# A change to a kernel

A Trainium2 kernel in Tile. Each change is traced through the code before it is run; then its result is given, and at the end why.

## The inputs

The reference program's inputs, by name, type and shape:

~~~text
x: float32 [6250, 256]
src: int32 [100000]
dst: int32 [100000]
edge_type_8: int32 [100000]
L0_gnn_W1: float32 [8, 256, 256]
L0_gnn_Wroot1: float32 [256, 256]
L0_gnn_b1: float32 [256]
L0_gnn_W2: float32 [8, 256, 256]
L0_gnn_Wroot2: float32 [256, 256]
L0_gnn_b2: float32 [256]
L0_ffn_Wg: float32 [256, 8]
L0_ffn_bg: float32 [8]
L0_ffn_W1: float32 [8, 256, 1024]
L0_ffn_b1: float32 [8, 1024]
L0_ffn_W2: float32 [8, 1024, 256]
L0_ffn_b2: float32 [8, 256]
~~~

## The kernel

This version passes the check below. Parts that the changes do not touch are left out, as marked.

~~~python
import math
from contextlib import ExitStack
import concourse.bass as bass
import concourse.tile as tile
from concourse import mybir
from concourse._compat import with_exitstack
from concourse.masks import make_identity
F32 = mybir.dt.float32
F16 = mybir.dt.float16
BF16 = mybir.dt.bfloat16
I32 = mybir.dt.int32
AF = mybir.ActivationFunctionType
OP = mybir.AluOpType
AX = mybir.AxisListType
ET = mybir.EngineType
PSUM = bass.MemoryType.PSUM
DRAM = bass.MemoryType.DRAM
P = 128
# ... lines 19 to 40 left out
def _list_offset(nc, pool, pos, cols, n_tiles, name):
    pi = pool.tile([P, cols], I32, name=f"{name}_pi")
    nc.vector.tensor_copy(pi, pos)
    lo = pool.tile([P, cols], I32, name=f"{name}_lo")
    nc.vector.tensor_scalar(lo, pi, P - 1, None, op0=OP.bitwise_and)
    nc.vector.tensor_scalar(pi, pi, 7, None, op0=OP.logical_shift_right)
    off = pool.tile([P, cols], I32, name=f"{name}_off")
    nc.vector.scalar_tensor_tensor(off, lo, float(n_tiles), pi, op0=OP.mult, op1=OP.add)
# ... lines 49 to 54 left out
def _plan(N, E, R):
    T = -(-E // P)
    def windows(ts, n):
        mid = n // 2
        lo, hi = [0] * n, [-(1 << 30)] * n
        for t in ts:
            for k in range(n + 1):
                i0, i1 = t * P, max(0, t + k - mid) * P
                mean = N * (i1 * i1 - i0 * i0) / (E * E)
                sd = 2 * N * i0 / (E * E) * math.sqrt(abs(i1 - i0)) + 0.004 * abs(mean)
                if k < n:
                    lo[k] = min(lo[k] if t != ts[0] else 1 << 30, math.floor(mean - Z * sd) - (k < mid))
                if k:
                    hi[k - 1] = max(hi[k - 1], math.ceil(mean + Z * sd) + (1 if k <= mid else 2))
        shift = -min(lo)
        w = [(a + shift, b + shift) for a, b in zip(lo, hi)]
        return shift, w, max(b for _, b in w)
    NB = -(-N // P)
    mid = max(0, round((N / 4 - P / 2) / P))
    split = round(T * math.sqrt((mid + 0.5) * P / N))
    regions = []
    t = 0
    while t < T:
# ... lines 78 to 83 left out
        regions.append((t, n, ng, shift, w, width))
        t += n * ng
    groups = []
    for r, (t0, n, ng, *_) in enumerate(regions):
        for g in range(ng):
            groups.append((t0 + g * n, n, r))
    NG = len(groups)
    up = [g for g in range(NG) if groups[g][0] < split]
    down = list(range(NG - 1, len(up) - 1, -1))
    size = [sum(groups[g][1] for g in s) for s in (up, down)]
    seq, at, n = [], [0, 0], [0, 0]
    while len(seq) < NG:
        s = int(n[1] * (size[0] - EARLY) < n[0] * size[1])
        if at[s] == len((up, down)[s]):
            s = 1 - s
        g = (up, down)[s][at[s]]
        seq.append(g)
        at[s] += 1
        n[s] += groups[g][1]
    step = {g: q for q, g in enumerate(seq)}
    whole = []
    for b in range(NB):
        if b == mid:
            whole.append(NG - 1)
            continue
        p = math.sqrt((b + 1 if b < mid else b) * P / N)
        dev = Z * math.sqrt(E * p * (1 - p)) + 1
        t = int(min(E - 1, E * p + dev) // P) if b < mid else int((E * p - dev) // P)
        whole.append(step[next(g for g, (t0, n, _) in enumerate(groups) if t0 + n > t)])
    bounds = []
    for g in range(NG):
        taken = [b for b in range(NB) if whole[b] + TAKE < step[g]]
        if g < len(up):
            c = sum(b < mid for b in taken)
            bounds.append((c, min(c + RB, mid + 1)))
        else:
            c = NB - sum(b > mid for b in taken)
            bounds.append((max(c - RB, mid), c))
    return T, regions, groups, seq, len(up), mid, whole, bounds
@with_exitstack
def kernel_body(
    ctx: ExitStack,
    tc: tile.TileContext,
    x: bass.AP,
    src: bass.AP,
    dst: bass.AP,
    etype: bass.AP,
    gW1: bass.AP,
    gR1: bass.AP,
    gb1: bass.AP,
    gW2: bass.AP,
    gR2: bass.AP,
    gb2: bass.AP,
    Wg: bass.AP,
    bg: bass.AP,
    fW1: bass.AP,
    fb1: bass.AP,
    fW2: bass.AP,
    fb2: bass.AP,
    out: bass.AP,
):
    nc = tc.nc
    N, D = x.shape
    E = src.shape[0]
    R = gW1.shape[0]
    X = fW1.shape[0]
    H = fW1.shape[2]
    KD = D // P
    KH = H // P
    NB = -(-N // P)
    LAST = N - (NB - 1) * P
    assert D == 2 * P and R == 8 and X == 8 and H % 512 == 0 and N * R < 65535
    EC = E // P
    ER = E - EC * P
    C = EC + (1 if ER else 0)
    NT = EC + NB
    TK = 2 * P
# ... lines 161 to 167 stand in the diff
    EPS = 1e-5
    S3 = 3 * D
    const = ctx.enter_context(tc.tile_pool(name="const", bufs=1))
    dram = ctx.enter_context(tc.tile_pool(name="dram", bufs=1, space=DRAM))
    def rows(i):
        return P if i < NB - 1 else LAST
    ident = const.tile([P, P], F32, name="ident")
    make_identity(nc, ident)
    ones = const.tile([P, P], F32, name="ones")
    nc.vector.memset(ones, 1.0)
    ones16 = const.tile([P, P], BF16, name="ones16")
    nc.vector.memset(ones16, 1.0)
    eps = const.tile([P, 1], F32, name="eps")
    nc.vector.memset(eps, EPS)
# ... lines 182 to 189 left out
    nc.vector.tensor_scalar(upper, iota_n, pcol, None, op0=OP.is_gt)
    bias1 = const.tile([P, D], F32, name="bias1")
    nc.scalar.dma_start(bias1, gb1.partition_broadcast(P))
    bias2 = const.tile([P, D], F32, name="bias2")
    nc.scalar.dma_start(bias2, gb2.partition_broadcast(P))
    wg = const.tile([P, KD, X], F32, name="wg")
    nc.scalar.dma_start(wg, Wg.rearrange("(k p) e -> p k e", p=P))
    bgb = const.tile([P, X], F32, name="bgb")
    nc.scalar.dma_start(bgb, bg.partition_broadcast(P))
    lg = const.tile([P, 2 * BG, X], F32, name="lg")
    nc.gpsimd.memset(lg, 0.0)
    b1c = const.tile([P, X, KH], F32, name="b1c")
# ... lines 202 to 204 left out
    nc.vector.tensor_scalar(rev, iota_t[:, :X], -1.0, float(X), op0=OP.mult, op1=OP.add)
    valid = const.tile([P, 1], F32, name="valid")
    nc.vector.tensor_scalar(valid, pcol, float(LAST), None, op0=OP.is_lt)
# ... lines 208 to 210 left out
    nc.vector.tensor_scalar(cum, iota_t[0:1, :X], float(CAP), None, op0=OP.mult)
    flag = const.tile([1, 1], I32, name="flag")
    elist = dram.tile([P * NT, 1], I32, name="elist")
    table = [dram.tile([N * R + 1, D], F32, name=f"table{k}") for k in range(2)]
    xs = [dram.tile([N, S3], BF16, name=f"xs{k}") for k in range(2)]
    xnd = dram.tile([N + 1, D + X], F32, name="xnd")
    tlist = dram.tile([X * CAP + X * TK, 1], I32, name="tlist")
    psum = None
    def indices(row, t, n, engine, last):
        _, got = nc.values_load_multi_w_load_instructions(
            row[0:1, t : t + n], engines=[engine], min_val=0, max_val=last,
            skip_runtime_bounds_check_because=REASON)
        return got
    def statistics(mv, a, n, pool):
        st = pool.tile([P, nc.vector.BN_STATS_DIM], F32, name="ln_st", bufs=3)
        nc.vector.bn_stats(st[:n], a)
        nc.vector.bn_aggr(mv[:n], st[:n])
    def normalise(o, a, n, pool):
# ... lines 229 to 231 left out
        nc.scalar.activation(rs[:n], mv[:n, 1:2], AF.Sqrt, bias=eps[:n], scale=1.0)
        nc.vector.reciprocal(rs[:n], rs[:n])
        nc.vector.tensor_scalar(o, a, mv[:n, 0:1], rs[:n], op0=OP.subtract, op1=OP.mult)
    def transposed(a, n, pool):
        pt = psum.tile([P, KD, P], F32, name="pt", tag=TT, bufs=TR)
        for k in range(KD):
            nc.tensor.transpose(pt[:, k, :n], a[:n, k * P : (k + 1) * P], ident[:n, :n])
        t = pool.tile([P, KD, P], F32, name="tT", bufs=2)
        nc.scalar.copy(t[:, :, :n], pt[:, :, :n])
        return t
    def gate(i, xT, n):
# ... lines 243 to 256 stand in the diff
    fast = ctx.enter_context(ExitStack())
    fl = fast.enter_context(tc.tile_pool(name="fl", bufs=1))
    idx = fl.tile([P, T], I32, name="idx")
    rel = fl.tile([P, T], F32, name="rel")
# ... lines 261 to 272 stand in the diff
        t4 = pool.tile([P, BG, 2, X], F32, name="rt4", tag="cn", bufs=1)
        eq = t4[:, :m, 0, :]
        revb = rev[:, None, :].to_broadcast([P, m, X])
        for s in range(2):
            nc.vector.tensor_reduce(top[:, s, :m], l, AX.X, OP.max)
            nc.vector.tensor_tensor(eq, l, top[:, s, :m, None].to_broadcast([P, m, X]), OP.is_equal)
            nc.vector.tensor_tensor(eq, eq, revb, OP.mult)
            nc.vector.tensor_reduce(first[:, :m], eq, AX.X, OP.max)
            nc.vector.tensor_tensor(oh[:, :m, s, :], revb, first[:, :m, None].to_broadcast([P, m, X]), OP.is_equal)
            if s == 0:
                nc.vector.scalar_tensor_tensor(l, oh[:, :m, 0, :], -3.0e38, l, op0=OP.mult, op1=OP.add)
        for j, b in enumerate(bs):
            if rows(b) < P:
                nc.vector.tensor_scalar(oh[:, j], oh[:, j], valid, None, op0=OP.mult)
        tw = pool.tile([P, BG, 2], F32, name="rtw", bufs=1)
        nc.vector.tensor_tensor(top[:, 1, :m], top[:, 1, :m], top[:, 0, :m], OP.subtract)
        nc.scalar.activation(top[:, 1, :m], top[:, 1, :m], AF.Exp)
        pp = psum.tile([P, 512], F32, name="rpp", tag=tag, bufs=bufs)
# ... lines 291 to 296 stand in the diff
                             skip_group_check=True)
        nc.vector.tensor_scalar(top[:, 0, :m], top[:, 1, :m], 1.0, None, op0=OP.add)
        nc.vector.reciprocal(tw[:, :m, 0], top[:, 0, :m])
        nc.vector.tensor_tensor(tw[:, :m, 1], top[:, 1, :m], tw[:, :m, 0], OP.mult)
        nc.vector.tensor_tensor(t4[:, :m], oh[:, :m], tw[:, :m, :, None].to_broadcast([P, m, 2, X]), OP.mult)
        wd = pool.tile([P, BG, X], F32, name="rwd", bufs=2)
        nc.vector.tensor_tensor(wd[:, :m], t4[:, :m, 0, :], t4[:, :m, 1, :], OP.add)
        nc.vector.tensor_tensor(t4[:, :m], oh[:, :m], pos[:, :m], OP.mult)
        rank = pool.tile([P, BG, 2], F32, name="rrank", bufs=2)
        nc.vector.tensor_reduce(rank[:, :m], t4[:, :m], AX.X, OP.add)
        num = pool.tile([P, BG, 2, X], BF16, name="rnum", bufs=2)
        nc.vector.tensor_scalar(num[:, :m], oh[:, :m], pcol1, None, op0=OP.mult)
        at = pool.tile([1, BG, X], I32, name="rat", bufs=2)
        for j in range(m):
# ... lines 311 to 317 stand in the diff
        col = pool.tile([P, 2, P], BF16, name="rcol", tag="hb", bufs=1)
        pl = psum.tile([P, 512], F32, name="rpl", tag=tag, bufs=bufs)
# ... lines 320 to 336 stand in the diff
    def load_gnn_weights(W, root, pool, queue):
        w = pool.tile([P, KD, R + 1, D], F32, name="gw", bufs=1)
        for k in range(KD):
            queue.dma_start(w[:, k, :R, :], W[:, k * P : (k + 1) * P, :].rearrange("r p e -> p r e"))
            queue.dma_start(w[:, k, R, :], root[k * P : (k + 1) * P, :])
        return w
    mvs = fl.tile([P, NB, 2], F32, name="mvs")
    rs = fl.tile([P, NB], F32, name="rs")
    nmr = fl.tile([P, NB], F32, name="nmr")
    with tc.tile_pool(name="prep", bufs=1, side="right") as pp, \
# ... lines 347 to 352 stand in the diff
            nc.gpsimd.memset(t[:, FC:, :], pad)
            nc.scalar.dma_start(t[:, :FC, :], a[: FC * P * P].rearrange("(c t p) -> t c p", c=FC, p=P))
            if EC > FC * P:
                nc.scalar.dma_start(t[: EC - FC * P, FC, :], a[FC * P * P : EC * P].rearrange("(t p) -> t p", p=P))
            if ER:
                nc.scalar.dma_start(t[EC - FC * P : EC - FC * P + 1, FC, :ER], a[EC * P :].rearrange("(o p) -> o p", o=1))
            raw[name] = t
        zrow = pp.tile([1, D + X], F32, name="zrow")
        nc.gpsimd.memset(zrow, 0.0)
        nc.scalar.dma_start(xnd[N : N + 1, :], zrow)
        b1r = pp.tile([X * KH, P], F32, name="b1r")
        nc.scalar.dma_start(b1r, fb1.rearrange("e (k p) -> (e k) p", p=P))
        pt = psum.tile([P, 512], F32, name="ptb", tag="tr", bufs=2)
        nc.tensor.transpose(pt[:, : X * KH], b1r, ident[: X * KH, : X * KH])
        nc.scalar.copy(b1c.rearrange("p e k -> p (e k)"), pt[:, : X * KH])
        CH = 6
        chunks = [(i, min(i + CH, NB - 1)) for i in range(0, NB - 1, CH)] + [(NB - 1, NB)]
        def in_dram(a, c):
            i0, i1 = c
            n = rows(i0)
            return a[i0 * P : i0 * P + (i1 - i0 - 1) * P + n, :].rearrange("(i p) d -> p i d", p=n)
        xts = []
        for c in chunks:
            xt = pp.tile([P, CH, D], F32, name="xt", bufs=len(chunks))
            nc.sync.dma_start(xt[: rows(c[0]), : c[1] - c[0]], in_dram(x, c))
            xts.append(xt)
        def stats_of(q):
            i0, i1 = chunks[q]
            n = rows(i0)
            for i in range(i0, i1):
                statistics(mvs[:, i, :], xts[q][:n, i - i0], n, pp)
            nc.scalar.activation(rs[:n, i0:i1], mvs[:n, i0:i1, 1], AF.Sqrt, bias=eps[:n], scale=1.0)
            nc.vector.reciprocal(rs[:n, i0:i1], rs[:n, i0:i1])
            nc.vector.scalar_tensor_tensor(nmr[:n, i0:i1], mvs[:n, i0:i1, 0], -1.0, rs[:n, i0:i1],
                                           op0=OP.mult, op1=OP.mult)
# ... lines 388 to 390 left out
        def split(q):
            i0, i1 = chunks[q]
            m, n = i1 - i0, rows(i0)
            xt = xts[q]
            xb = pp.tile([P, CH, 3, D], BF16, name="xb", bufs=3)
# ... lines 396 to 400 left out
        def edges():
            flat = []
            for name in ("dst", "et", "src"):
                f = pp.tile([P, NC, P], F32, name=f"f_{name}")
                nc.vector.tensor_copy(f, raw[name])
                o = idx if name == "src" else pp.tile([P, T], F32, name=f"t_{name}")
                for c0 in range(0, NC, 4):
                    pt = psum.tile([P, 4, P], F32, name="ptp", tag="tr", bufs=2)
# ... lines 409 to 412 left out
                flat.append(o)
            dd, ee, _ = flat
            tb = pp.tile([1, T], F32, name="tb")
            gb = pp.tile([1, NG], F32, name="gb")
            lo = pp.tile([P, T], F32, name="lo")
            hi = pp.tile([P, T], F32, name="hi")
            g0 = 0
            for t0, n, ng, shift, w, width in regions:
                f = dd[0:1, t0 : t0 + n * ng].rearrange("o (g n) -> o g n", n=n)[:, :, n // 2]
                nc.vector.tensor_scalar(gb[0:1, g0 : g0 + ng], f, float(-shift), None, op0=OP.add)
                nc.vector.tensor_copy(tb[0:1, t0 : t0 + n * ng].rearrange("o (g n) -> o g n", n=n),
                                      gb[0:1, g0 : g0 + ng, None].to_broadcast([1, ng, n]))
                for k, (a, b) in enumerate(w):
                    nc.gpsimd.memset(lo[:, t0 : t0 + n * ng].rearrange("p (g n) -> p g n", n=n)[:, :, k], float(a))
                    nc.gpsimd.memset(hi[:, t0 : t0 + n * ng].rearrange("p (g n) -> p g n", n=n)[:, :, k], float(b))
                g0 += ng
            lap = pp.tile([1, NG], F32, name="lap")
            nc.vector.tensor_scalar(lap, gb, 0.0, -1.0, op0=OP.is_ge, op1=OP.add)
            for m in range(RING, N, RING):
                nc.vector.scalar_tensor_tensor(lap, gb, float(m), lap, op0=OP.is_ge, op1=OP.add)
            nc.vector.scalar_tensor_tensor(lap, lap, float(-RING), gb, op0=OP.mult, op1=OP.add)
            nc.vector.tensor_copy(offs, lap)
            dlo = pp.tile([P, T], F32, name="dlo")
            dhi = pp.tile([P, T], F32, name="dhi")
            for o, k in ((dlo, 0), (dhi, 1)):
                g = 0
                while g < NG:
                    h = g
                    while h < NG and bounds[h][k] == bounds[g][k]:
                        h += 1
                    nc.gpsimd.memset(o[:, begin(g) : begin(h)], float(bounds[g][k] * P))
                    g = h
            drel = pp.tile([P, T], F32, name="drel")
            for c0 in range(0, T, 512):
                c1 = min(T, c0 + 512)
                pt = psum.tile([P, 512], F32, name="pbt", tag="tr", bufs=2)
                nc.tensor.matmul(pt[:, : c1 - c0], ones[0:1, :], tb[0:1, c0:c1], start=True, stop=True)
                nc.vector.tensor_tensor(drel[:, c0:c1], dd[:, c0:c1], pt[:, : c1 - c0], OP.subtract)
            nc.vector.scalar_tensor_tensor(rel, ee, float(WIN), drel, op0=OP.mult, op1=OP.add)
            ok = pp.tile([P, T], F32, name="ok")
            nc.vector.tensor_tensor(ok, drel, lo, OP.is_ge)
            nc.vector.tensor_tensor(lo, drel, hi, OP.is_lt)
            nc.vector.tensor_tensor(ok, ok, lo, OP.mult)
            for o, op in ((dlo, OP.is_ge), (dhi, OP.is_lt)):
                nc.vector.tensor_tensor(o, dd, o, op)
                nc.vector.tensor_tensor(ok, ok, o, OP.mult)
            if ER:
                nc.vector.scalar_tensor_tensor(ok[:, T - 1 : T], pcol, float(ER), ok[:, T - 1 : T],
                                               op0=OP.is_lt, op1=OP.mult)
            oks = pp.tile([P, 1], F32, name="oks")
            nc.vector.tensor_reduce(oks, ok, AX.X, OP.add)
            pt = psum.tile([P, 512], F32, name="pbt", tag="tr", bufs=2)
            nc.tensor.matmul(pt[0:1, 0:1], oks, ones[:, 0:1], start=True, stop=True)
            nc.vector.tensor_scalar(flag, pt[0:1, 0:1], float(E), None, op0=OP.is_ge)
        def begin(g):
            return groups[g][0] if g < NG else T
# ... lines 469 to 475 left out
    with tc.If(go == 1) as cmp:
        with ExitStack() as arm:
# ... lines 478 to 491 left out
            def layer(k):
# ... lines 493 to 495 left out
                def tiles_in(g):
                    t0, n, r = groups[g]
                    pg = psum.tile([P, nd, R, WIN], F32, name="pg", tag="pg", bufs=2)
                    wd = regions[r][5]
                    nc.scalar.copy(pg[:, :nd, :, :wd], zeros[:, None, None, :wd].to_broadcast([P, nd, R, wd]))
                    got = []
                    ohs = ap.tile([P, OHW], BF16, name="oh", bufs=3)
                    o0 = 0
                    for t in range(t0, t0 + n):
# ... lines 505 to 510 left out
                        oh = ohs[:m, o0 : o0 + (b - a) * R].rearrange("p (r d) -> p r d", r=R)
# ... lines 512 to 516 left out
                def sums(g):
                    pg, got = state[g]
                    for ge, oh, m, a, b in got:
                        for c in range(KD):
                            for s in range(3):
                                nc.tensor.matmul(pg[:, c, :, a:b], ge[:m, s, c, :], oh, start=False, stop=False,
                                                 skip_group_check=True)
                        if nd > KD:
                            nc.tensor.matmul(pg[:, KD, :, a:b], ones16[:m], oh, start=False, stop=False,
                                             skip_group_check=True)
                def add(g):
                    pg, _ = state.pop(g)
                    s, c = int(g >= UP), g // 4 * 4
                    if state.get(("at", s)) != c:
                        state["at", s] = c
                        state["offs", s] = indices(offs, c, min(4, NG - c), ET.DVE, RING - 1)
                    wd = regions[groups[g][2]][5]
                    slot = rings[s][:, :nd, :, bass.ds(state["offs", s][g - c], wd)]
                    nc.vector.tensor_tensor(slot, pg[:, :nd, :, :wd], slot, OP.add)
                def root(b):
                    n = rows(b)
# ... lines 538 to 548 left out
                def of(b):
# ... lines 550 to 560 left out
                def counts(b):
                    s0 = (b % RB) * P
                    if s0 == 0:
                        wrap(of(b))
                    if k == 0:
                        cn = ap.tile([R, P], F32, name="cn", bufs=1)
                        nc.sync.dma_start(cn, of(b)[0:1, KD, :, s0 : s0 + P])
                        state["cn", b] = cn
                def invert(b):
                    if k == 0:
                        pc = psum.tile([P, 512], F32, name="pc", tag="mm", bufs=MM)
                        nc.tensor.transpose(pc[:, :R], state.pop(("cn", b)), ident[:R, :R])
                        nc.vector.tensor_scalar(invs[:, b], pc[:, :R], 1.0, None, op0=OP.max)
                        nc.vector.reciprocal(invs[:, b], invs[:, b])
                def project(b):
                    n = rows(b)
                    xT = state.pop(("x", b))
                    s0 = (b % RB) * P
                    ring = of(b)
# ... lines 580 to 582 left out
                    for i in range(0, R + 1, 2):
                        pr = psum.tile([P, 2, D], F32, name="pr", tag="mm", bufs=MM)
                        for j, (r, chunks) in enumerate(lhs[i : i + 2]):
                            for c in range(KD):
                                nc.tensor.matmul(pr[:n, j], chunks[c], w[:, c, r, :], start=(c == 0), stop=(c == KD - 1))
                        for j, (r, _) in enumerate(lhs[i : i + 2]):
                            if r == R:
                                extra = bias1 if k == 0 else state.pop(("xb", b))
                                nc.vector.tensor_tensor(h[:n], pr[:n, j], extra[:n], OP.add)
                            else:
                                nc.vector.scalar_tensor_tensor(h[:n], pr[:n, j], invs[:n, b, r : r + 1], h[:n],
                                                               op0=OP.mult, op1=OP.add)
                    state["h", b] = h
                def clear(b):
                    s0 = (b % RB) * P
                    at = of(b)[:, :nd, :, s0 : s0 + P]
                    nc.scalar.copy(at, zeros[:, None, None, 0:1].to_broadcast([P, nd, R, P]))
                def finish(b):
                    n = rows(b)
                    h = state.pop(("h", b))
                    at = slice(b * P, b * P + n)
                    if k == 0:
# ... lines 605 to 611 left out
                        nc.sync.dma_start(xs[1][at, :], hb[:n].rearrange("p s d -> p (s d)"))
                        state["o", b] = h
                    else:
                        nc.sync.dma_start(out[at, :], h[:n])
                        xn = ap.tile([P, D], F32, name="r1", bufs=1)
                        normalise(xn[:n], h[:n], n, ap)
                        nc.sync.dma_start(xnd[at, :D], xn[:n])
                        state["o", b] = xn
                def turn(b):
                    n = rows(b)
                    a = state.pop(("o", b))
                    if k == 0:
                        pt = psum.tile([P, KD, P], F32, name="pt", tag=TT, bufs=TR)
                        for c in range(KD):
                            nc.tensor.transpose(pt[:, c, :n], a[:n, c * P : (c + 1) * P], ident[:n, :n])
                        nc.scalar.copy(hTs[:, b, :, :n], pt[:, :, :n])
                    else:
                        state["t", b] = transposed(a, n, ap)
                def logits(b):
                    if k == 1:
                        gate(place[b], state.pop(("t", b)), rows(b))
                        for o, bs in batches[:-1]:
                            if b == bs[-1]:
# ... lines 635 to 641 stand in the diff
                    for d, f in ((-1, root), (0, counts), (1, invert), (2, project), (2, clear), (2, finish), (3, turn), (4, logits)):
                        due.setdefault(q + d, []).append((f, b))
                todo = []
                def batch():
                    if todo:
                        append(*todo.pop(0), ap, "rt", 2)
                due.setdefault(joined, []).append((join, mid))
                def run(q, *fs):
                    for f, b in due.get(q, []):
                        if f in fs:
                            f(b)
                for q in range(NG + 5):
                    batch()
                    if q + 1 < NG:
                        tiles_in(seq[q + 1])
                    run(q, project, clear)
                    run(q, turn)
                    run(q, finish)
                    if q < NG:
                        sums(seq[q])
                    run(q, invert, logits)
# ... lines 663 to 668 stand in the diff
                with tc.tile_pool(name=f"fpsum{k}", bufs=1, space=PSUM) as psum:
                    layer(k)
    with cmp.Else():
        with ExitStack() as arm:
            TR = 2
            MM = 4
            TT = "tr"
            psum = arm.enter_context(tc.tile_pool(name="gpsum", bufs=1, space=PSUM))
            accp = arm.enter_context(tc.tile_pool(name="accp", bufs=1))
            acc = accp.tile([P, NB + 1, D], F32, name="acc")
            nc.gpsimd.memset(acc[:, NB - 1 : NB + 1, :], 0.0)
            lay = arm.enter_context(ExitStack())
            lists = lay.enter_context(tc.tile_pool(name="lists", bufs=1))
            blocks = lists.tile([1, NT], I32, name="blocks")
            inv = lists.tile([P, NK + R], F32, name="inv")
            yp = lay.enter_context(tc.tile_pool(name="yp", bufs=2))
            def project(i, xT, w, tab):
                n = rows(i)
                ys = yp.tile([P, R * D], F32, name="ys", bufs=2)
                for c in range(R * D // 512):
                    py = psum.tile([P, 512], F32, name="py", tag="mm", bufs=4)
# ... lines 690 to 694 left out
                pr = psum.tile([P, 512], F32, name="pr", tag="mm", bufs=4)
# ... lines 696 to 700 left out
            for tab in table:
                nc.scalar.dma_start(tab[N * R : N * R + 1, :], zrow)
            with tc.tile_pool(name="sortp", bufs=1, side="right") as sp:
                raw = {}
                for name, a, pad in (("dst", dst, (NB + 1) * P), ("src", src, 0), ("et", etype, 0)):
                    t = sp.tile([P, C], I32, name=f"{name}_i")
# ... lines 707 to 711 left out
                fill = sp.tile([P, NT], I32, name="fill")
                nc.vector.memset(fill, PAD)
                nc.sync.dma_start(elist.rearrange("(p t) o -> p (t o)", p=P), fill)
                bi = sp.tile([P, C], I32, name="bi")
# ... lines 716 to 718 left out
                di = sp.tile([P, C], I32, name="di")
# ... lines 720 to 722 left out
                cnt = sp.tile([P, NB], F32, name="cnt")
                for d in range(NB):
                    oh = sp.tile([P, C], F32, name="oh", bufs=2)
                    nc.vector.tensor_scalar(oh, bf, float(d), None, op0=OP.is_equal, op1=OP.add,
                                            accum_out=cnt[:, d : d + 1])
                pb = psum.tile([P, 2, P], F32, name="pb", tag="sm", bufs=1)
                nc.tensor.matmul(pb[:, 0, :NB], upper, cnt, start=True, stop=True)
                nc.tensor.matmul(pb[:, 1, :NB], ones, cnt, start=True, stop=True)
                tot = sp.tile([P, 2, NB], F32, name="tot")
                nc.vector.tensor_copy(tot, pb[:, :, :NB])
                tl = _tiles_of(nc, sp, tot[:, 1, :], NB, "eb")
                ends = sp.tile([P, NB], F32, name="ends")
                _prefix(nc, ends, tl)
                base = sp.tile([P, NB], F32, name="base")
                nc.vector.tensor_tensor(base, ends, tl, OP.subtract)
                nc.vector.scalar_tensor_tensor(base, base, float(P), tot[:, 0, :], op0=OP.mult, op1=OP.add)
                pos = sp.tile([P, C], F32, name="pos")
                nc.vector.memset(pos, 1.0)
                for d in range(NB):
                    oh = sp.tile([P, C], F32, name="oh", bufs=2)
                    nc.vector.tensor_scalar(oh, bf, float(d), None, op0=OP.is_equal)
                    sc = sp.tile([P, C], F32, name="sc", bufs=2)
                    nc.vector.tensor_tensor_scan(sc, oh, oh, base[:, d : d + 1], op0=OP.add, op1=OP.max)
                    nc.vector.copy_predicated(pos, oh.bitcast(I32), sc)
                nc.vector.tensor_scalar(pos, pos, -1.0, None, op0=OP.add)
                off = _list_offset(nc, sp, pos, C, NT, "eo")
                se = sp.tile([P, C], F32, name="se")
                nc.vector.scalar_tensor_tensor(se, raw["src"], float(R), raw["et"], op0=OP.mult, op1=OP.add)
                val = sp.tile([P, C], I32, name="val")
                nc.vector.scalar_tensor_tensor(val, df, float(1 << 16), se, op0=OP.mult, op1=OP.add)
                for j in range(C):
                    n = P if j < EC else ER
                    s = nc.gpsimd.indirect_dma_start(
                        out=elist[:, :], out_offset=bass.IndirectOffsetOnAxis(ap=off[:n, j : j + 1], axis=0),
                        in_=val[:n, j : j + 1], in_offset=None)
                    if j:
                        tc.declare_no_dep(s.ins, group="elist", reason="every edge has a slot of its own")
                    tc.add_to_no_dep_group("elist", s.ins)
                _sum_index(nc, blocks, ends, ones, psum, sp, iota_t, NB, NT, "eb")
                w = load_gnn_weights(gW1, gR1, yp, nc.scalar)
                for i in range(NB):
                    n = rows(i)
# ... lines 765 to 771 left out
                nc.vector.scalar_tensor_tensor(key, bf, float(R), raw["et"], op0=OP.mult, op1=OP.add)
                iota_k = sp.tile([P, NK], F16, name="iota_k")
                nc.vector.tensor_copy(iota_k, iota_t[:, :NK])
                pk = psum.tile([P, 512], F32, name="pk", tag="pk", bufs=1)
                for j in range(C):
                    a = sp.tile([P, P], F16, name="ca", bufs=4)
                    nc.vector.tensor_scalar(a, iota_k[:, :P], df[:, j : j + 1], None, op0=OP.is_equal)
                    b = sp.tile([P, NK], F16, name="cb", bufs=4)
                    nc.vector.tensor_scalar(b, iota_k, key[:, j : j + 1], None, op0=OP.is_equal)
# ... lines 781 to 784 left out
            ap = lay.enter_context(tc.tile_pool(name="aggp", bufs=2, side="right"))
            packed = ap.tile([P, NT], I32, name="packed", bufs=1)
            nc.sync.dma_start(packed, elist.rearrange("(p t) o -> p (t o)", p=P))
            idx = ap.tile([P, NT], I32, name="idx", bufs=1)
            nc.vector.tensor_scalar(idx, packed, 0xFFFF, None, op0=OP.bitwise_and)
            ei = ap.tile([P, NT], I32, name="ei", bufs=1)
# ... lines 791 to 796 left out
            wt = ap.tile([P, NT], F32, name="wt", bufs=1)
            G = 4
            def weigh(t0):
# ... lines 800 to 802 left out
                blk = indices(blocks, t0, g, ET.PE, NB)
                a4 = ap.tile([P, G, P], F32, name="a4")
                nc.vector.tensor_tensor(a4[:, :g], iota_n[:, None, :].to_broadcast([P, g, P]),
                                        dl[:, t0 : t0 + g, None].to_broadcast([P, g, P]), OP.is_equal)
                pa = psum.tile([P, G, P], F32, name="pa", tag="tr", bufs=2)
# ... lines 808 to 811 left out
                pw = psum.tile([P, G, R], F32, name="pw", tag="mm", bufs=4)
                for k in range(g):
                    nc.tensor.matmul(pw[:, k, :], aT[:, k, :], inv[:, bass.ds(blk[k] * R, R)], start=True, stop=True)
                b4 = ap.tile([P, G, R], F32, name="b4")
                nc.vector.tensor_tensor(b4[:, :g], iota_t[:, None, :R].to_broadcast([P, g, R]),
                                        ef[:, t0 : t0 + g, None].to_broadcast([P, g, R]), OP.is_equal)
                nc.vector.tensor_tensor(b4[:, :g], pw[:, :g], b4[:, :g], OP.mult)
                nc.vector.tensor_reduce(wt[:, t0 : t0 + g], b4[:, :g], AX.X, OP.add)
            AHEAD = 4 * G
            def aggregate(tab, weighed):
                blk = []
                for t in range(0, 0 if weighed else AHEAD, G):
                    weigh(t)
                for t in range(NT):
                    if not weighed and t % G == 0:
                        weigh(t + AHEAD)
                    if t % 8 == 0:
                        blk = indices(blocks, t, min(8, NT - t), ET.DVE, NB)
                    ge = ap.tile([P, D], F32, name="ge", bufs=12)
                    nc.gpsimd.indirect_dma_start(
                        out=ge, out_offset=None, in_=tab[:, :],
                        in_offset=bass.IndirectOffsetOnAxis(ap=idx[:, t : t + 1], axis=0))
                    aw = ap.tile([P, P], F32, name="aw", bufs=4)
                    nc.vector.tensor_scalar(aw, iota_n, dl[:, t : t + 1], wt[:, t : t + 1],
                                            op0=OP.is_equal, op1=OP.mult)
                    pg = psum.tile([P, 512], F32, name="pg", tag="mm", bufs=4)
                    nc.tensor.matmul(pg[:, :D], aw, ge, start=True, stop=True)
                    slot = acc[:, bass.ds(blk[t % 8], 1), :].rearrange("p a d -> p (a d)")
                    nc.vector.tensor_tensor(slot, pg[:, :D], slot, OP.add)
            aggregate(table[0], weighed=False)
            w = load_gnn_weights(gW2, gR2, yp, nc.scalar)
            for i in range(NB):
                n = rows(i)
# ... lines 845 to 851 left out
            aggregate(table[1], weighed=True)
            lay.close()
            with tc.tile_pool(name="ggate", bufs=2) as gp, tc.If(go == 0):
                for o, bs in batches:
                    for j, i in enumerate(bs):
                        n = rows(i)
                        nc.sync.dma_start(out[i * P : i * P + n, :], acc[:n, i, :])
                        xn = gp.tile([P, D], F32, name="xn", bufs=3)
                        normalise(xn[:n], acc[:n, i, :], n, gp)
                        nc.sync.dma_start(xnd[i * P : i * P + n, :D], xn[:n])
                        gate(o + j, transposed(xn, n, gp), n)
# ... lines 863 to 876 stand in the diff
    starts = rp.tile([1, MT], I32, name="starts")
    more = rp.tile([1, 1], I32, name="more")
    with tc.tile_pool(name="gatep", bufs=1, side="right") as gp:
        tl = gp.tile([1, X], F32, name="tl")
        ti = gp.tile([1, X], I32, name="ti")
        nc.vector.scalar_tensor_tensor(ti, iota_t[0:1, :X], float(-CAP), cum, op0=OP.mult, op1=OP.add)
        nc.vector.tensor_scalar(ti, ti, float(TK - 1), None, op0=OP.add)
        nc.vector.tensor_scalar(ti, ti, TK.bit_length() - 1, None, op0=OP.logical_shift_right)
        nc.vector.tensor_copy(tl, ti)
        two = gp.tile([1, 2, X], F32, name="two")
        _prefix(nc, two[:, 0], tl)
        nc.vector.tensor_scalar(two[:, 1], tl, float(-TK), float(CAP), op0=OP.mult, op1=OP.add)
        nc.vector.tensor_scalar(more, two[:, 0, X - 1 : X], float(USUAL), None, op0=OP.is_gt)
        pe = psum.tile([P, 512], F32, name="pe", tag="sm", bufs=1)
        for i in range(2):
            nc.tensor.matmul(pe[:X, i : i + 1], two[0:1, i], ones[0:1, 0:1], start=True, stop=True)
        col = gp.tile([X, 2], F32, name="col")
        nc.vector.tensor_copy(col, pe[:X, :2])
        passed = gp.tile([X, MT], F32, name="passed")
        nc.vector.tensor_scalar(passed, iota_t[:X, :MT], col[:, 0:1], None, op0=OP.is_ge)
        pc = psum.tile([P, 512], F32, name="pc", tag="sm", bufs=1)
        nc.tensor.matmul(pc[0:1, :MT], ones[:X, 0:1], passed, start=True, stop=True)
        nc.tensor.matmul(pc[0:1, 256 : 256 + MT], col[:, 1:2], passed, start=True, stop=True)
        nc.vector.tensor_scalar(experts, pc[0:1, :MT], float(X - 1), None, op0=OP.min)
# ... lines 901 to 918 stand in the diff
                regs["at", t + i] = v
        ti = ep.tile([P, HF], I32, name="ti", bufs=6)
        nc.sync.dma_start(ti, tlist[bass.ds(regs["at", t], TK), :].rearrange("(p f) o -> p (f o)", f=HF))
        live["t", t] = ti
# ... lines 923 to 928 stand in the diff
            nc.gpsimd.indirect_dma_start(
                out=xg, out_offset=None, in_=xnd[:, :],
                in_offset=bass.IndirectOffsetOnAxis(ap=live["t", t][:, f : f + 1], axis=0))
            live["g", t, f] = xg
    def turned(t):
        wt = ep.tile([P, HF], F32, name="wt", bufs=4)
        pt = psum.tile([P, KD, TK], F32, name="pt", tag="tr", bufs=2)
        for f in range(HF):
            xg = live.pop(("g", t, f))
            for k in range(KD):
                nc.tensor.transpose(pt[:, k, f * P : (f + 1) * P], xg[:, k * P : (k + 1) * P], ident)
            nc.vector.tensor_copy(wt[:, f : f + 1], xg[:, D:][:, bass.ds(regs[ET.DVE, t], 1)])
        xT = ep.tile([P, KD, TK], F32, name="xT", bufs=2)
        nc.vector.tensor_copy(xT, pt)
        live["x", t] = xT
        live["v", t] = wt
    def hidden(t):
        xT, w1 = live.pop(("x", t)), live.pop(("w", t))
        bcol = ep.tile([P, KH], F32, name="bcol")
        nc.vector.tensor_copy(bcol, b1c[:, bass.ds(regs[ET.DVE, t], 1), :].rearrange("p a k -> p (a k)"))
        hT = ep.tile([P, KH, TK], F32, name="hT", bufs=3)
        for h in range(KH):
            ph = psum.tile([P, 512], F32, name="ph", tag="mm", bufs=4)
            for k in range(KD):
                nc.tensor.matmul(ph[:, :TK], w1[:, k, h * P : (h + 1) * P], xT[:, k, :], start=(k == 0), stop=(k == KD - 1))
# ... lines 954 to 965 stand in the diff
            nc.vector.tensor_scalar(fo, fo, wt[:, f : f + 1], None, op0=OP.mult)
            nc.gpsimd.indirect_dma_start(
                out=out[:, :], out_offset=bass.IndirectOffsetOnAxis(ap=ti[:, f : f + 1], axis=0),
# ... lines 969 to 975 stand in the diff
    run(0, USUAL)
    with tc.If(rest == 1):
        run(USUAL, MT)
_INS = ['x', 'src', 'dst', 'edge_type_8', 'L0_gnn_W1', 'L0_gnn_Wroot1', 'L0_gnn_b1', 'L0_gnn_W2',
        'L0_gnn_Wroot2', 'L0_gnn_b2', 'L0_ffn_Wg', 'L0_ffn_bg', 'L0_ffn_W1', 'L0_ffn_b1', 'L0_ffn_W2', 'L0_ffn_b2']
_OUTS = [((6250, 256), 'float32')]
def kernel(**inputs):
    import numpy as _np
    import concourse.bacc as _bacc
    import concourse.tile as _tile
# ... lines 986 to 989 left out
    for name in _INS:
        a = _np.ascontiguousarray(inputs[name])
        arrays[f"in_{name}_dram"] = a
        args.append(nc.dram_tensor(f"in_{name}_dram", a.shape, _mybir.dt.from_np(a.dtype), kind="ExternalInput").ap())
    for i, (shape, dtype) in enumerate(_OUTS):
        dt = _mybir.dt.from_np(_np.dtype(dtype))
        args.append(nc.dram_tensor(f"out_{i}_dram", shape, dt, kind="ExternalOutput").ap())
# ... lines 997 to 1001 left out
~~~

## The check

Each version is built for the chip and then run in the instruction-level simulator with its race detector on. The run must end, and the outputs must be finite and agree with the reference within bounds. A version can fail by a data race, a semaphore race, a deadlock, NaN or inf, wrong values, a read of memory that it has not written, or a refusal by the build. The simulator fills memory that was never written with NaN and refuses most reads of bytes that still belong to an earlier tile. Tile gives a tile its slot at its first write; tiles of one tag take their slots in the order in which the code first writes them, while other ready work may be reordered; a deadlock over slots is found when the kernel is built.

## Change 1, to the kernel above

~~~diff
--- before.py
+++ after.py
@@ -161,7 +161,7 @@
     MT = (2 * N) // TK + X
     USUAL = (2 * N) // TK + X // 2 + 1
     BG = 4
-    CAP = N + 3 * P
+    CAP = N + 4 * P
     NK = NB * R
     assert NK <= 512 and NT * P < 1 << 24
     PAD = N * R + (P << 16)
@@ -243,14 +243,15 @@
         pl = psum.tile([P, 512], F32, name="pl", tag="mm", bufs=MM)
         for k in range(KD):
             nc.tensor.matmul(pl[:n, :X], xT[:, k, :n], wg[:, k, :], start=(k == 0), stop=(k == KD - 1))
-        nc.vector.tensor_tensor(lg[:n, i % (2 * BG), :], pl[:n, :X], bgb[:n], OP.add)
+        nc.vector.tensor_tensor(lg[:n, slot[i], :], pl[:n, :X], bgb[:n], OP.add)
     T, regions, groups, seq, UP, mid, whole, bounds = _plan(N, E, R)
     assert T == C
     NG = len(groups)
     order = sorted(range(NB), key=lambda b: (whole[b], b))
     place = {b: i for i, b in enumerate(order)}
-    ends = sorted({*range(BG - 1, NB - 2, BG), NB - 3, NB - 2, NB - 1})
+    ends = sorted({*range(BG - 1, NB - 2, BG), NB - 3, NB - 1})
     batches = [(o, order[o : e + 1]) for o, e in zip([0] + [e + 1 for e in ends], ends)]
+    slot = {o + j: k % 2 * BG + j for k, (o, bs) in enumerate(batches) for j in range(len(bs))}
     RING = RB * P
     OV = WIN * R
     OHW = max(sum((b - a) * R for a, b in r[4]) for r in regions)
@@ -261,12 +262,9 @@
     offs = fl.tile([1, NG], I32, name="offs")
     iota16 = fl.tile([P, OV], F16, name="iota16")
     nc.vector.tensor_copy(iota16, iota_t[:, :OV])
-    lastids = fl.tile([X, 3 * P], I32, name="lastids")
-    nc.vector.memset(lastids, N)
-    nc.scalar.dma_start(tlist[X * CAP :, :].rearrange("(e c) o -> e (c o)", e=X), lastids[:, P:])
-    def choose(bs, o, pool, tag, bufs):
+    def choose(bs, o, pool, tag, bufs, last=False):
         m = len(bs)
-        l = lg[:, o % (2 * BG) : o % (2 * BG) + m, :]
+        l = lg[:, slot[o] : slot[o] + m, :]
         oh = pool.tile([P, BG, 2, X], BF16, name="roh", tag="roh", bufs=1)
         top = pool.tile([P, 2, BG], F32, name="rtop", bufs=1)
         first = pool.tile([P, BG], F32, name="rfirst", bufs=1)
@@ -291,6 +289,12 @@
         pos = pp[:, : BG * 2 * X].rearrange("p (j s e) -> p j s e", j=BG, s=2)
         tot = pp[:, 256 : 256 + BG * X].rearrange("p (j e) -> p j e", j=BG)
         nc.tensor.matmul(pos[:, :m], upper16, oh[:, :m], start=True, stop=False, skip_group_check=True)
+        for j in range(m - 1 if last else 0):
+            for s in range(2):
+                for i in range(j + 1, m):
+                    for z in range(2):
+                        nc.tensor.matmul(pos[:, i, z, :], ones16, oh[:, j, s, :], start=False, stop=False,
+                                         skip_group_check=True)
         nc.tensor.matmul(pos[:, :m, 1, :], ones16, oh[:, :m, 0, :], start=False, stop=True, skip_group_check=True)
         for s in range(2):
             nc.tensor.matmul(tot[0:1, :m], ones16[:, 0:1], oh[:, :m, s, :], start=(s == 0), stop=(s == 1),
@@ -311,7 +315,41 @@
             nc.vector.tensor_copy(at[:, j, :], cum)
             nc.vector.tensor_tensor(cum, cum, tot[0:1, j, :], OP.add)
         return num, rank, wd, at
-    def append(j, b, last, chosen, pool, tag, bufs):
+    def append_last(bs, chosen, pool, tag, bufs):
+        num, rank, wd, at = chosen
+        m = len(bs)
+        M = m * P
+        ids = pool.tile([X, M + TK], I32, name="lastids")
+        nc.gpsimd.memset(ids[:, M:], N)
+        blk = pool.tile([P, 2, 2, X], BF16, name="lastblk")
+        pl = psum.tile([P, 512], F32, name="rpl", tag=tag, bufs=bufs)
+        ph = psum.tile([P, 512], F32, name="rph", tag=tag, bufs=bufs)
+        k = 0
+        for j, b in enumerate(bs):
+            n = rows(b)
+            nc.sync.dma_start(xnd[b * P : b * P + n, D:], wd[:n, j, :])
+            nc.vector.tensor_scalar(blk[:, j], num[:, j], 0.0, float(b), op0=OP.is_gt, op1=OP.mult)
+            for s in range(2):
+                col = pool.tile([P, M], BF16, name="lastcol", bufs=2)
+                nc.vector.tensor_scalar(col, iota16[:, :M], rank[:, j, s : s + 1], None, op0=OP.is_equal)
+                for o, w in ((pl, num), (ph, blk)):
+                    nc.tensor.matmul(o[:X, :M], w[:, j, s, :], col, start=(k == 0), stop=(k == 2 * m - 1))
+                k += 1
+        hi = pool.tile([X, M], F32, name="lasthi")
+        nc.vector.tensor_scalar(hi, ph[:X, :M], float(P), -1.0, op0=OP.mult, op1=OP.add)
+        lo = pool.tile([X, M], F32, name="lastlo")
+        nc.vector.tensor_scalar(lo, pl[:X, :M], 0.0, float(N + 1), op0=OP.is_equal, op1=OP.mult)
+        nc.vector.tensor_tensor(lo, lo, hi, OP.add)
+        nc.vector.tensor_tensor(ids[:, :M], pl[:X, :M], lo, OP.add)
+        flat = at.rearrange("o j e -> o (j e)")
+        at_ = [indices(flat, 0, X, g, X * CAP) for g in (ET.SP, ET.Activation)]
+        for e in range(X):
+            st = (nc.sync, nc.scalar)[e % 2].dma_start(
+                tlist[bass.ds(at_[e % 2][e], M + TK), :].rearrange("c o -> o c"), ids[e : e + 1, :])
+            if e:
+                tc.declare_no_dep(st.ins, group="tlist", reason="every expert has a list of its own")
+            tc.add_to_no_dep_group("tlist", st.ins)
+    def append(j, b, chosen, pool, tag, bufs):
         num, rank, wd, at = chosen
         n = rows(b)
         nc.sync.dma_start(xnd[b * P : b * P + n, D:], wd[:n, j, :])
@@ -320,17 +358,13 @@
         for s in range(2):
             nc.vector.tensor_scalar(col[:, s], iota16[:, :P], rank[:, j, s : s + 1], None, op0=OP.is_equal)
             nc.tensor.matmul(pl[:X, :P], num[:, j, s, :], col[:, s], start=(s == 0), stop=(s == 1))
-        t = lastids if last else pool.tile([X, P], I32, name="rids", bufs=1)
-        w = 3 * P if last else P
+        t = pool.tile([X, P], I32, name="rids", bufs=2)
         nc.vector.tensor_scalar(t[:, :P], pl[:X, :P], 0.0, float(N + 1 - b * P), op0=OP.is_equal, op1=OP.mult)
         nc.vector.scalar_tensor_tensor(t[:, :P], pl[:X, :P], float(b * P - 1), t[:, :P], op0=OP.add, op1=OP.add)
         flat = at.rearrange("o j e -> o (j e)")
         ends = indices(flat, j * X, X, ET.SP, X * CAP)
-        if last:
-            other = indices(flat, j * X, X, ET.Activation, X * CAP)
-            ends = [(other if e % 2 else ends)[e] for e in range(X)]
         for e in range(X):
-            st = (nc.scalar if last and e % 2 else nc.sync).dma_start(tlist[bass.ds(ends[e], w), :].rearrange("c o -> o c"), t[e : e + 1, :])
+            st = nc.sync.dma_start(tlist[bass.ds(ends[e], P), :].rearrange("c o -> o c"), t[e : e + 1, :])
             if e:
                 tc.declare_no_dep(st.ins, group=f"tlist{b}", reason="every expert has a list of its own")
             tc.add_to_no_dep_group(f"tlist{b}", st.ins)
@@ -347,6 +381,9 @@
             tc.tile_pool(name="ppsum", bufs=1, space=PSUM) as psum:
         NC = -(-T // P)
         FC = EC // P
+        none = pp.tile([X, TK], I32, name="none")
+        nc.gpsimd.memset(none, N)
+        nc.scalar.dma_start(tlist[X * CAP :, :].rearrange("(e c) o -> e (c o)", e=X), none)
         raw = {}
         for name, a, pad in (("dst", dst, 0), ("et", etype, 0), ("src", src, 0)):
             t = pp.tile([P, NC, P], I32, name=f"r_{name}")
@@ -635,7 +672,7 @@
                                 while todo and todo[0][-1] is not todo[-1][-1]:
                                     batch()
                                 c = choose(bs, o, ap, "rt", 2)
-                                todo.extend((j, i, False, c) for j, i in enumerate(bs))
+                                todo.extend((j, i, c) for j, i in enumerate(bs))
                 tiles_in(seq[0])
                 due = {}
                 for b, q in enumerate(whole):
@@ -663,6 +700,8 @@
                     if q < NG:
                         add(seq[q])
                     run(q, root, counts, join)
+                    if q > NG:
+                        batch()
                 while todo:
                     batch()
             for k in range(2):
@@ -863,14 +902,14 @@
                     if i != order[-1]:
                         c = choose(bs, o, gp, "mm", MM)
                         for j, i in enumerate(bs):
-                            append(j, i, False, c, gp, "mm", MM)
+                            append(j, i, c, gp, "mm", MM)
     TR = 2
     MM = 4
     TT = "tr"
     psum = ctx.enter_context(tc.tile_pool(name="psum", bufs=4, space=PSUM))
     with tc.tile_pool(name="lastp", bufs=1) as gp:
         o, bs = batches[-1]
-        append(0, bs[0], True, choose(bs, o, gp, "mm", MM), gp, "mm", MM)
+        append_last(bs, choose(bs, o, gp, "mm", MM, last=True), gp, "mm", MM)
     fast.close()
     rp = ctx.enter_context(tc.tile_pool(name="rp", bufs=1, side="right"))
     experts = rp.tile([1, MT], I32, name="experts")
@@ -901,18 +940,17 @@
         nc.vector.scalar_tensor_tensor(starts, iota_t[0:1, :MT], float(TK), pc[0:1, 256 : 256 + MT],
                                        op0=OP.mult, op1=OP.add)
     w2p = ctx.enter_context(tc.tile_pool(name="w2p", bufs=1))
-    fw2 = w2p.tile([P, X, KH, D], F32, name="fw2")
-    for e in range(X):
-        nc.scalar.dma_start(fw2[:, e], fW2[e].rearrange("(k p) d -> p k d", p=P))
+    warm = w2p.tile([P, 1], F32, name="warm")
+    nc.scalar.activation(warm, eps, AF.Gelu)
     b2b = w2p.tile([P, X, D], F32, name="b2b")
-    nc.sync.dma_start(b2b.rearrange("p e d -> p (e d)"), fb2.rearrange("e d -> (e d)").partition_broadcast(P))
+    nc.scalar.dma_start(b2b.rearrange("p e d -> p (e d)"), fb2.rearrange("e d -> (e d)").partition_broadcast(P))
     ep = ctx.enter_context(tc.tile_pool(name="ep", bufs=2))
     HF = TK // P
     live = {}
     regs = {}
     def load(t, t0, t1):
         if (t - t0) % 4 == 0:
-            for g in (ET.PE, ET.DVE, ET.SP):
+            for g in (ET.DVE, ET.SP):
                 for i, v in enumerate(indices(experts, t, min(4, t1 - t), g, X - 1)):
                     regs[g, t + i] = v
             for i, v in enumerate(indices(starts, t, min(4, t1 - t), ET.SP, X * CAP + (X - 1) * TK)):
@@ -923,6 +961,10 @@
         w1 = ep.tile([P, KD, H], F32, name="w1", bufs=3)
         nc.sync.dma_start(w1, fW1[bass.ds(regs[ET.SP, t], 1)].rearrange("a (k p) h -> p (a k) h", p=P))
         live["w", t] = w1
+    def second(t):
+        w2 = ep.tile([P, KH, D], F32, name="w2", bufs=4)
+        nc.sync.dma_start(w2, fW2[bass.ds(regs[ET.SP, t], 1)].rearrange("a (k p) d -> p (a k) d", p=P))
+        live["s", t] = w2
     def gather(t):
         for f in range(HF):
             xg = ep.tile([P, D + X], F32, name="xg", bufs=6)
@@ -954,12 +996,11 @@
             nc.scalar.activation(hT[:, h, :], ph[:, :TK], AF.Gelu, bias=bcol[:, h : h + 1], scale=1.0)
         live["h", t] = hT
     def output(t):
-        hT, wt, ti = (live.pop((a, t)) for a in "hvt")
+        hT, wt, ti, w2 = (live.pop((a, t)) for a in "hvts")
         for f in range(HF):
             po = psum.tile([P, 512], F32, name="po", tag="mm", bufs=4)
             for k in range(KH):
-                rhs = fw2[:, bass.ds(regs[ET.PE, t], 1), k, :].rearrange("p a d -> p (a d)")
-                nc.tensor.matmul(po[:, :D], hT[:, k, f * P : (f + 1) * P], rhs, start=(k == 0), stop=(k == KH - 1))
+                nc.tensor.matmul(po[:, :D], hT[:, k, f * P : (f + 1) * P], w2[:, k, :], start=(k == 0), stop=(k == KH - 1))
             fo = ep.tile([P, D], F32, name="fo", bufs=4)
             b2 = b2b[:, bass.ds(regs[ET.DVE, t], 1), :].rearrange("p a d -> p (a d)")
             nc.vector.tensor_tensor(fo, po[:, :D], b2, OP.add)
@@ -969,7 +1010,7 @@
                 in_=fo, in_offset=None, bounds_check=N - 1, oob_is_err=False, compute_op=OP.add)
     def run(t0, t1):
         for t in range(t0, t1 + 5):
-            for d, f in ((0, load), (1, gather), (2, turned), (3, hidden), (5, output)):
+            for d, f in ((0, load), (1, gather), (2, second), (2, turned), (3, hidden), (5, output)):
                 if t0 <= t - d < t1:
                     f(t - d, *((t0, t1) if f is load else ()))
     rest = nc.values_load(more[0:1, 0:1], min_val=0, max_val=1, skip_runtime_bounds_check_because="a comparison")
~~~

### Trace

1. Hunks in order.
- `CAP` becomes N + 4P = 6762; `tlist` grows.
- `gate` and `choose` index `lg` by `slot`; `ends` drops NB-2.
- `lastids` leaves `fl`; `none` in `pp` fills the tail of `tlist`.
- `choose(last=True)` adds cross-block matmuls into `pos` in bank `rpp`.
- New `append_last`: `ids`, `blk`, `lastcol`, `hi`, `lo`, PSUM `pl` and `ph` (tag "mm").
- `append` loses `last`; `rids` gets bufs=2.
- An extra `batch()` for q > NG.
- `fw2` is removed; `warm` is added; `b2b` moves to the scalar queue; `second` loads `w2` (bufs=4) per tile.

2. Batches. N = 6250 gives NB = 49 and LAST = 106. `range(3, 47, 4)` gives 3 to 43, so ends = 3, ..., 43, 46, 48. Batches k = 0..10 hold four blocks, k = 11 holds places 44-46, k = 12 holds 47-48. `slot`: k = 11 gives 4, 5, 6; k = 12 gives 0, 1; k = 10 gives 0-3. For places below 47, `slot[i]` equals i % 8. Place 47 would have been 7 and would have wrapped, which the new table avoids. `blk` has 2 in its j dim and m = 2, so it fits.

3. Is `lg` slot 0 overwritten before batch 10 is chosen? `logits` calls `choose` right after the gate of `bs[-1]`, and blocks are gated in `order`. `due` is filled by increasing b within one q, matching the sort key `(whole[b], b)`. So `choose` of batch 10 is traced at place 43, ahead of the gate of place 47, and the `lg` accesses are tracked.

4. The Else arm. `if i != order[-1]` tests the last i of each batch, which for batch 12 is `order[-1]`; that batch is left to `append_last`. Both its gates run in the arm.

5. PSUM bits in `choose`. The first matmul, `start=True`, clears bank `rpp` on all quadrants and writes `pos[:, :2]`, columns 0-31. With m = 2, j = 0 and i = 1, four matmuls add `ones16.T @ oh[:, 0, s, :]` into `pos[:, 1, z, :]` with `start=False`, onto set bits. The following `ones16` matmul adds the s = 0 totals into s = 1. The `tot` matmul with `start=True` comes afterwards and, by the Trainium skill, "PSUM — Partial Sum Buffer", clears bits only, so the `pos` data survives. For expert e, block 1 ranks start at block 0's count: choice 0 of block 0, choice 1 of block 0, then block 1. A token picks an expert at most once, so ranks are distinct and below 256 = M. Padded rows have `oh` zeroed by `valid`.

6. Ids in `append_last`. `num` is `oh * pcol1`; `append` computes `pl + b*P - 1`, consistent with `pcol1` = p + 1 (its line is left out). `blk = (num > 0) * b`, b ≤ 48, exact in bf16. `col` compares `iota16[:, :256]` with `rank`; OV = WIN·8 with WIN left out, and `col` is 0 or 1. `pl[e, c]` = p + 1 and `ph[e, c]` = b, each group in its own bank, start at k = 0, stop at k = 3. Filled column: `hi` = 128b − 1, `lo` = hi, id = 128b + p. Empty column: `hi` = −1, `lo` = 6251 − 1, id = 6250 = N. Each vector op has one PSUM input. `ids[:, 256:512]` is memset to N. Three "mm" tiles (`rpp`, `pl`, `ph`) fit MM = 4.

7. List space. `indices(flat, 0, X, ...)` reads `at[:, 0, :]`, the count before the batch, while `cum` advances by both blocks' `tot`. The write is 512 entries from at most e·CAP + 6250 − 234, below (e+1)·CAP. The `ti` reads of 256 entries round a list up by at most 255 past its end; the batch supplies at least 256 padding entries. Idle tiles start at t·256 + Σ(CAP − tl·256); with t ≥ Σtl that is at or above X·CAP, and the largest excess is t − Σtl ≤ 55 − 49 = 6 tiles, inside the `none` region of 8·256.

8. Ordering of `tlist` writes. Group "tlist" is new, so only the eight stores of `append_last` are freed from one another; their regions are disjoint by step 7. The first store keeps its dependencies on earlier writers, and `declare_no_dep` names only the group's members. With `rids` at bufs=2 the buffer no longer chains consecutive `append` calls, but their groups differ by b, so write-after-write on `tlist` stays tracked. `none` is written by memset and then read by one DMA into a region nobody else writes.

9. The extra `batch()`. It pops a `todo` entry earlier, in the same order; `c` is complete when queued, and `todo[0][-1]` is still `c`. `rat`, `rnum`, `rrank` keep bufs=2 and the `while todo` guard before `choose` stands.

10. Slots of `w2`. At trip t the order is load(t), gather(t−1), second(t−2), turned, hidden(t−3), output(t−5). When second(t−2) is traced, the live tiles are t−5, t−4, t−3, t−2, since output(t−5) comes later: four, equal to bufs=4. Its slot was held by t−6, released by output(t−6) in trip t−1. Trip 6: `w2` of tile 4 takes the slot of tile 0, read in trip 5. The tensor work of output(t−6) needs only earlier traced items, so no cycle forms through the sync queue. USUAL = 53, MT = 56; the second `run` has three tiles.

11. Registers. `regs[ET.SP, t]` is now used two trips after `load`. Values for tiles 0-3 load at trip 0 and the last use is trip 5, after the reload at trip 4, so two sets of four expert values overlap briefly on SP, beside four `starts`. The DVE values already live five trips under the same `indices` helper. The Trainium skill does not say how many registers SP holds; twelve values is a modest number. The PE loads go with their only user.

12. Space. `fw2` held 8·KH·256·4 bytes per partition; `w2` holds 4·KH·256·4, half of it. `lastids` frees 1536 bytes in `fl`, `rids` adds 512 in `ap`. `lastp` gains about 2048 + 64 + 1024 + 1024 + 1024 bytes at a time when the arm pools are closed. `none` adds 1024 bytes in `pp`; that total cannot be formed.

13. `warm`. It reads `eps`, memset at the start, and is never read; Gelu of 1e-5 is finite. `w2` viewed as `p (a k) d` has the same form as `w1`, shape [P, KH, D], and `w2[:, k, :]` is an SBUF fp32 operand beside fp32 `hT`. `b2b` is a plain copy, legal on the scalar queue.

14. Weighing. No traced step reaches a failure. Remaining risks: a build refusal over unseen sizes (OV below 256, space in `pp`, SP registers), then an ordering gap among `tlist` stores. The riskiest new access is the 512-entry store in `append_last`, closed by `CAP = N + 4 * P` and `nc.gpsimd.memset(ids[:, M:], N)`. The version is expected to pass.

Verdict before the run: it passes the check (chance of passing: 77 in 100).

### Result

The version failed with a data race.

~~~text
RaceCondition: Single-core race (core 0)
WRITE(tlist_105) without proper synchronization with prior op WRITE(tlist_105) that updates DMAHW7_49 to 448, but this WRITE only waited on DMAHW7_49 >= 432. Both are SDMA packets (numbered per (queue, engine) ring, over the whole run, in the order their producers registered them): prior is packets on HWDGE queue of SP (qSPDynamicHW) engines 0 (#191 on engine 0); current is packets on HWDGE queue of SP (qSPDynamicHW) engines 0 (#198 on engine 0): same ring (engine 0), but no packet from #191 up to (not including) #198 carries DMB or WB, and a bit on the later packet itself orders nothing befor [cut]
Prior Instruction I-15911 :  SP DMACopy wait:S[DMAHW7_49]>=432 out=[dt.int32@tlist_105_set:R[SP_tmp_99293][[128, 1], [1, 128]], R64[SP_bcreg1_lo:SP_bcreg1_hi]] in=[dt.int32@rids_15890_set+128:[[128, 1], [1, 128]], R64[SP_bcreg1_lo:SP_bcreg1_hi]] queue=qSPDynamicHW mode=Copy oob_is_err=True cce_op=AluOpType.bypass single_packet=False ant_dge_precooked=True  update:S[DMAHW7_49]+=16
Current Instruction I-15972 :  SP DMACopy wait:S[DVE_49]>=5303 out=[dt.int32@tlist_105_set:R[SP_tmp_99315][[128, 1], [1, 128]], R64[SP_bcreg1_lo:SP_bcreg1_hi]] in=[dt.int32@rids_15951_set+128:[[128, 1], [1, 128]], R64[SP_bcreg1_lo:SP_bcreg1_hi]] queue=qSPDynamicHW mode=Copy oob_is_err=True cce_op=AluOpType.bypass single_packet=False ant_dge_precooked=True  update:S[DMAHW6_49]+=16
~~~

## Trying a fix

The cut message names two 128-entry SP stores into `tlist`, both from offset 128 of a `rids` tile, so e = 1 of two successive `append` calls. The current one waits only for `DVE_49` >= 5303, while the earlier one takes `DMAHW7_49` to 448 and only 432 is covered. A list grows by its count but each store writes 128 entries, so the stores overlap. `declare_no_dep` frees e > 0 from its group's e = 0, through which it would likely inherit older writers. Before, one `rids` buffer made the next DVE write wait for all eight stores; `bufs=2` in `append` removed that. A repair must order each store after its predecessor's completion. Restoring the single buffer does so and keeps the eight stores mutually free.

~~~diff
--- before.py
+++ after.py
@@ -359,5 +359,5 @@
             nc.vector.tensor_scalar(col[:, s], iota16[:, :P], rank[:, j, s : s + 1], None, op0=OP.is_equal)
             nc.tensor.matmul(pl[:X, :P], num[:, j, s, :], col[:, s], start=(s == 0), stop=(s == 1))
-        t = pool.tile([X, P], I32, name="rids", bufs=2)
+        t = pool.tile([X, P], I32, name="rids", bufs=1)
         nc.vector.tensor_scalar(t[:, :P], pl[:X, :P], 0.0, float(N + 1 - b * P), op0=OP.is_equal, op1=OP.mult)
         nc.vector.scalar_tensor_tensor(t[:, :P], pl[:X, :P], float(b * P - 1), t[:, :P], op0=OP.add, op1=OP.add)
~~~

With one `rids` slot, the DVE write for a block waits for the eight stores of the preceding block, and every new store waits for that DVE write. Space shrinks by 512 bytes, and the passing version held the same chain. `append_last` frees its e > 0 stores likewise, but follows the conditional, as the old last `append` did. A fault hidden in its longer store, in the extra `batch()` or in `second` remains possible, though none is seen. Chance of passing: 83 in 100.

The patched version passed the check.

The pass confirms that the single `rids` buffer restores the missing order, which cures the fault; the patched version was not run on a chip. The patch gives up the second buffer, so the vector write of one block's ids into `rids` can no longer overlap the previous block's stores. The `e > 0` stores of `append_last` keep the same freedom: their order after earlier appends likely rests on the end of the conditional, which no run tested alone.

## Why change 1 failed

The deciding rule is in the Trainium skill, "DMA: Bandwidth & Descriptors": writes of one ring may finish out of order, and only a completion semaphore orders them. Before the change, reuse of the one `rids` slot carried that wait. By the same page a chip could be harmed (not run): late padding could replace real token ids with 6250, dropping an expert's contribution.

The trace in hindsight. Step 8 saw the lost protection and dismissed it: "With `rids` at bufs=2 the buffer no longer chains consecutive `append` calls, but their groups differ by b, so write-after-write on `tlist` stays tracked." It assumed that a store marked `declare_no_dep` still waits directly on the previous block's stores; no printed line says so, and the message shows no such wait. The same assumption underlies the step's claim that the stores of `append_last` are freed only from one another.

The step never computed the overlap: 128 entries written per expert, `cum` advanced by `tot[0:1, j, :]`, about 256/8 = 32 on average. That overlap, seven of eight stores marked `declare_no_dep`, and the removal of the one visible chain were grounds to forecast a race. Step 14 listed "an ordering gap among `tlist` stores" but ranked it last and chose the `append_last` store as riskiest.

Step 7's "6250 − 234" assumes the 106-row block is in the last batch. `order` sorts by `whole`, which places `mid` = 12 at or near the end, so the batch likely holds 256 tokens; the bound holds either way.

To carry over. When `bufs` rises on a tile that is the source of DMA stores marked `declare_no_dep`, compute whether the destinations of successive calls overlap, and name the line that makes the later store wait for the earlier one's completion once the slot no longer does.
